# A change to a kernel

A Trainium2 kernel in raw Bass. Each change is traced through the code before it is run; then its result is given, and at the end why.

## The inputs

The reference program's inputs, by name, type and shape:

~~~text
x: float32 [64, 64, 128]
ctx_1024: float32 [64, 64, 128]
g_xattn: float32 [2]
g_ffn: float32 [2]
L0_xattn_Wq: float32 [128, 128]
L0_xattn_Wk: float32 [128, 128]
L0_xattn_Wv: float32 [128, 128]
L0_xattn_Wo: float32 [128, 128]
L0_ffn_ln1_w: float32 [2, 128]
L0_ffn_ln1_b: float32 [2, 128]
L0_ffn_ln2_w: float32 [2, 128]
L0_ffn_ln2_b: float32 [2, 128]
L0_ffn_wq: float32 [2, 128, 128]
L0_ffn_wk: float32 [2, 128, 128]
L0_ffn_wv: float32 [2, 128, 128]
L0_ffn_wo: float32 [2, 128, 128]
L0_ffn_bq: float32 [2, 128]
L0_ffn_bk: float32 [2, 128]
L0_ffn_bv: float32 [2, 128]
L0_ffn_bo: float32 [2, 128]
L0_ffn_gate_w: float32 [2, 128, 8]
L0_ffn_gate_b: float32 [2, 8]
L0_ffn_e_w1: float32 [2, 8, 128, 512]
L0_ffn_e_b1: float32 [2, 8, 512]
L0_ffn_e_w2: float32 [2, 8, 512, 128]
L0_ffn_e_b2: float32 [2, 8, 128]
L1_xattn_Wi_w: float32 [8, 384]
L1_xattn_Wi_b: float32 [8]
L1_xattn_Wf_w: float32 [8, 384]
L1_xattn_Wf_b: float32 [8]
L1_xattn_gn_w: float32 [128]
L1_xattn_gn_b: float32 [128]
L1_ffn_weight_int8: int8 [128, 128]
L1_ffn_weight_scale: float32 [128, 1]
L1_ffn_bias: float32 [128]
~~~

## The kernel

This version passes the check below. Parts that the changes do not touch are left out, as marked.

~~~python
from contextlib import ExitStack
import concourse.bass as bass
from concourse import mybir
P = 128
NSEQ, SEQ, D = 64, 64, 128
TOK = NSEQ * SEQ
NT = TOK // P
SPT = P // SEQ
HEADS, HD = 16, 8
MH, MHD = 8, 16
NE, DFF = 8, 512
CH = DFF // P
BLK = 512
NB = TOK // BLK
SUB = BLK // P
LAYERS = 2
L_SCORES, L_WEIGH, L_OUT = 4, 5, 7
VBUFS = 4
QT = 2
QW = QT * P
ITEMS = 2 * NSEQ
NPAIR = (ITEMS + NE) // 2
PLACES = 2 * NPAIR
EPS = 1e-5
NEG = -1e30
MAGIC = 12582912.0
ROW0_PAIRS = 3.0
F32 = mybir.dt.float32
BF16 = mybir.dt.bfloat16
I8 = mybir.dt.int8
U32 = mybir.dt.uint32
I32 = mybir.dt.int32
ALU = mybir.AluOpType
ACT = mybir.ActivationFunctionType
AXX = mybir.AxisListType.X
def seen(eng, sem, value):
# ... lines 37 to 42 stand in the diff
    return (t - par) * (each // 2) + each
def pipeline(eng, steps, n=NT, unroll=4):
    last = max(step[0] for step in steps)
    head = (last + unroll) // unroll * unroll
    def call(step, t, k):
        step[1](t, k % 2, *(k % buffers for buffers in step[2:]))
    for i in range(head):
        for step in steps:
            if i >= step[0]:
                call(step, i - step[0], i - step[0])
    with eng.Fori(head // unroll, n // unroll, 1) as turn:
        i0 = turn * unroll
        for u in range(unroll):
            for step in steps:
                call(step, i0 + (u - step[0]), u - step[0])
    for i in range(n, n + last):
        for step in steps:
            if i - step[0] < n:
                call(step, i - step[0], i - step[0])
def build(nc, A, out):
    with ExitStack() as ctx:
        def sb(name, shape, dt=F32):
            return ctx.enter_context(nc.sbuf_tensor(name, shape, dt))
        def psum(name, cols):
            return ctx.enter_context(nc.psum_tensor(name, [P, cols], F32))
        def sem(name):
            return ctx.enter_context(nc.semaphore(name))
        def tile(buf, t):
            return buf[:, bass.ds(t * P, P)]
        x_res = sb("x_res", [P, NT * D])
        inner = sb("inner", [P, NT * D])
        h_t = sb("h_t", [P, TOK])
        w12 = sb("w12", [P, 2 * NE * DFF])
        w1 = w12[:, 0:NE * DFF].rearrange("p (e n) -> p e n", e=NE)
        w2 = w12[:, NE * DFF:2 * NE * DFF].rearrange("p (e c d) -> p e c d", e=NE, c=CH)
        o_all = w12[:, 0:NT * MH * (MHD + 1)].rearrange("p (t h d) -> p t h d", t=NT, h=MH)
        wraw = sb("wraw", [P, 4, D])
        wx = sb("wx", [P, 4, D])
        wself = sb("wself", [P, LAYERS, 4, D])
        gatew = sb("gatew", [P, LAYERS, NE])
        vecs = sb("vecs", [78, D])
        vec_t = sb("vec_t", [P, 78])
        wg_raw = sb("wg_raw", [2 * MH, 3, D])
        wg_t = sb("wg_t", [P, 3, 2 * MH])
        w8 = sb("w8", [P, D // 4], I32)
        w8f = sb("w8f", [P, D])
        w8t = sb("w8t", [P, D], BF16)
        rows = sb("rows", [1, 1024])
        rowb = sb("rowb", [P, 5 * D + 16])
        tg = sb("tg", [P, 4])
        coef = sb("coef", [P, 4])
        b2src = sb("b2src", [3, NE, D])
        b2a = sb("b2a", [3, NE, D])
        b2hi = sb("b2hi", [3, NE, D], BF16)
        b2mid = sb("b2mid", [3, NE, D], BF16)
        b2lo = sb("b2lo", [3, NE, D], BF16)
        b2rows = sb("b2rows", [3, NE, SUB, D], BF16)
        ident = sb("ident", [P, P])
        identb = sb("identb", [P, P], BF16)
        ones_row = sb("ones_row", [1, P])
        ones3 = sb("ones3", [3, P], BF16)
        kmask = sb("kmask", [P, 8, SEQ])
        kmask4 = sb("kmask4", [P, 4, SEQ])
        vmask = sb("vmask", [P, SPT * HEADS, HD])
        vmask16 = sb("vmask16", [P, SPT * MH, MHD])
        causal = sb("causal", [P, 8, SEQ], BF16)
        block_ones = sb("block_ones", [P, P])
        block_tri = sb("block_tri", [P, P])
        delta = sb("delta", [P, MH, SEQ])
        row3 = sb("row3", [3, 3])
        iota8 = sb("iota8", [P, NT, NE])
        before = sb("before", [NSEQ, NSEQ])
        ones_seq = sb("ones_seq", [NSEQ, P])
        place_no = sb("place_no", [NSEQ, PLACES])
        pair_no = sb("pair_no", [1, NPAIR, NE])
        seq_col = sb("seq_col", [NSEQ, 1])
        b2w = sb("b2w", [NE, D])
        stats = sb("stats", [P, NT, 6])
        mean = sb("mean", [P, NT])
        half_gap = sb("half_gap", [P, NT])
# ... lines 123 to 137 left out
        vbd = sb("vbd", [P, VBUFS, SPT, HEADS, HD + 1])
        vbd16 = sb("vbd16", [P, 2, SPT, MH, MHD + 1])
        rowmax = sb("rowmax", [P, 2, HEADS])
        work = sb("work", [P, 2 * CH * BLK])
        shifted = work[:, 0:2048].rearrange("p (b n) -> p b n", b=2)
        probs = work[:, 2048:4096].rearrange("p (b n) -> p b n", b=2)
# ... lines 144 to 149 left out
        recip = sb("recip", [P, 2, HEADS])
# ... lines 151 to 186 left out
        ctil = probs[:, :, 512:1024]
# ... lines 188 to 196 left out
        ps_t = psum("ps_t", 1024)
        ps_o = psum("ps_o", 512)
        ps_x = psum("ps_x", 512)
# ... lines 200 to 203 left out
        bn_done stat_link vare_ready std_ready rstd_ready xn_ready xt_ready xts_ready ctx_used
        proj_ready qk_ready kbd_ready vbd_ready scores_ready max_ready shifted_ready probs_ready
        pt_ready pts_ready o_ready recip_ready y_ready yt_ready yts_ready outp_ready x_updated
# ... lines 207 to 210 left out
        csum_ps avec_ready adiag_ready a_ready d_ready ctil_ready qcopy_ready o_stored negmd_ready emd_ready
# ... lines 212 to 214 left out
        S = {n: sem(n) for n in names.split()}
# ... lines 216 to 219 left out
        ATT = {"x": 0, 0: NT, 1: 2 * NT, "m": 3 * NT}
        TB = {"x": 0, 0: NT, "p0": 2 * NT, 1: 3 * NT, "p1": 4 * NT, "m": 5 * NT}
        UPD = {"x": 0, 0: NT, 1: 2 * NT, "m": 3 * NT}
# ... lines 223 to 283 left out
        def _(sp):
            sp.dma_start(x_res[:, :].rearrange("p (t d) -> p t d", d=D), x_v).then_inc(S["x_loaded"], 16)
            for dst, src in small_loads[:N_WLOADS // 2]:
                sp.dma_start(dst, src).then_inc(S["weights_loaded"], 16)
            def ctx_load(base):
                def fn(t, par):
                    seen(sp, S["ctx_used"], base + t - 1)
                    sp.dma_start(ctx_in[:, par, :], ctx_v[bass.ds(t, 1), :, :].rearrange("a p d -> p (a d)")
                                 ).then_inc(ctx_loaded[par], 16)
# ... lines 293 to 323 left out
        def _(pool):
# ... lines 325 to 332 left out
            fresh(pool.memset(ident[:, :], 0.0))
            select(ident[:, :], [[-1, P]], 0, 1, ALU.not_equal, 1.0)
# ... lines 335 to 353 left out
            for buf, nh, hd in ((vbd, HEADS, HD), (vbd16, MH, MHD)):
# ... lines 355 to 376 left out
            fresh(pool.memset(before[:, :], 1.0))
            select(before[:, :], [[1, NSEQ]], -1, -1)
# ... lines 379 to 388 left out
            def kbd_step(base):
                def fn(t, par):
                    pool.wait_ge(S["qk_ready"], base + t + 1)
                    seen(pool, S["scores_ready"], base + t - 1)
                    for r in range(2):
                        i = pool.tensor_tensor(kbd[:, par, r * 4:(r + 1) * 4, :].rearrange("p a (b k) -> p (a b) k", k=SEQ),
                                               kts[:, par, r:r + 1, :].to_broadcast([P, 8, SEQ]),
                                               kmask[:, :, :], ALU.mult)
                    i.then_inc(S["kbd_ready"], 1)
                return fn
            def ht_step(base):
                def fn(t, par):
                    pool.wait_ge(S["xts_ready"], TB[base] + t + 1)
                    pool.tensor_copy(tile(h_t, t), xts[:, par, :]).then_inc(S["ht_stored"], 1)
# ... lines 403 to 417 left out
            def store_xct(t, par):
                pool.wait_ge(S["xts_ready"], TB["m"] + t + 1)
# ... lines 420 to 463 left out
        def _(act):
            for dst, src in small_loads[N_WLOADS // 2:]:
                act.dma_start(dst, src).then_inc(S["weights_loaded"], 16)
            k = [0]
            def copied(dst, src):
                k[0] += 1
                act.wait_ge(S["setup_t"], k[0])
                nc.scalar.copy(dst, src).then_inc(S["setup_copied"], 1)
            copied(wx[:, :, :].rearrange("p a d -> p (a d)"), ps_s[:, 0:4 * D])
            copied(vec_t[:, :], ps_t[:, 0:78])
            copied(vec2_t[:, :], ps_t[:, 512:520])
# ... lines 475 to 480 left out
            def evac_t(base, l, vk, both):
                def fn(t, par):
                    act.wait_ge(S["xt_ready"], TB[base] + t + 1)
                    if base in ("x", 0, 1):
                        seen(act, S["proj_ready"], ATT[base] + t - 1)
                    elif base == "m":
                        seen(act, S["gates_ps"], t - 1)
                        seen(act, S["xct_stored"], t - 1)
                    else:
                        seen(act, S["ht_stored"], int(base[1]) * NT + t - 1)
                        if base == "p0":
                            seen(act, S["logits_ps"], t - 1)
                    if base in (0, 1):
                        src = ps_x[:, 0:P].rearrange("p (s k) -> p s k", s=SPT)
                        for g in range(2):
                            i = nc.scalar.activation(kvt[:, par, :, g, :], src, ACT.Identity, bias=vec(vk + 1, l),
                                                     scale=vec(vk, l))
                    elif vk is None:
                        i = nc.scalar.copy(xts[:, par, :], ps_x[:, 0:P])
                    else:
                        i = nc.scalar.activation(xts[:, par, :], ps_x[:, 0:P], ACT.Identity,
                                                 bias=vec(vk + 1, l), scale=vec(vk, l))
                    if base == "x":
                        src = ps_x[:, P:2 * P].rearrange("p (s k) -> p s k", s=SPT)
                        for g in range(2):
                            i = nc.scalar.copy(kvt[:, par, :, g, :], src)
                    elif both:
                        i = nc.scalar.copy(cts[:, par, :], ps_x[:, P:2 * P])
                    i.then_inc(S["xts_ready"], 1)
                return fn
            def evac_qk(base, l):
                def fn(t, par):
                    act.wait_ge(S["proj_ready"], ATT[base] + t + 1)
                    seen(act, S["scores_ready"], ATT[base] + t - 1)
                    seen(act, S["kbd_ready"], ATT[base] + t - 1)
                    for g in range(SPT):
                        rows_ = slice(64 * g, 64 * g + 64)
                        cols_ = slice(SEQ * g, SEQ * g + SEQ)
                        if l is None:
                            nc.scalar.copy(qbd[rows_, par, :, cols_], ps_a[rows_, 0:P].rearrange("p (r k) -> p r k", r=2))
                        else:
                            for r in range(2):
                                nc.scalar.activation(qbd[rows_, par, r, cols_], ps_a[rows_, r * SEQ:(r + 1) * SEQ],
                                                     ACT.Identity, bias=qkbias(0, l, r, rows_))
                    if l is None:
                        i = nc.scalar.copy(kts[:, par, :, :], ps_a[:, P:2 * P].rearrange("p (r k) -> p r k", r=2))
                    else:
                        for r in range(2):
                            i = nc.scalar.activation(kts[:, par, r, :], ps_a[:, P + r * SEQ:P + (r + 1) * SEQ],
                                                     ACT.Identity, bias=qkbias(1, l, r, slice(0, P)))
                    i.then_inc(S["qk_ready"], 1)
                return fn
            def exp_step(base):
                def fn(t, par):
                    act.wait_ge(S["shifted_ready"], ATT[base] + t + 1)
                    seen(act, S["pt_ready"], ATT[base] + t - 1)
                    nc.scalar.activation(probs[:, par, :], shifted[:, par, :], ACT.Exp, scale=HD ** -0.5
                                         ).then_inc(S["probs_ready"], 1)
                return fn
            def evac_pt(base, width):
                def fn(t, par):
                    act.wait_ge(S["pt_ready"], ATT[base] + t + 1)
                    seen(act, S["o_ready"], ATT[base] + t - 1)
                    nc.scalar.copy(probs_t[:, par, 0:width], ps_t[:, 0:width]).then_inc(S["pts_ready"], 1)
                return fn
            def evac_yt(base, l):
                def fn(t, par):
                    act.wait_ge(S["yt_ready"], ATT[base] + t + 1)
                    seen(act, S["outp_ready"], ATT[base] + t - 1)
                    if l is None:
                        i = nc.scalar.copy(yts[:, par, :], ps_a[:, 0:P])
                    else:
                        i = nc.scalar.activation(yts[:, par, :], ps_a[:, 0:P], ACT.Identity, bias=vec(6, l))
                    i.then_inc(S["yts_ready"], 1)
                return fn
            def attention(base, l):
                pipeline(act, [(L_OUT, evac_yt(base, l)), (L_WEIGH, evac_pt(base, 1024)), (L_SCORES, exp_step(base)),
                               (1, evac_t(base, l, None if l is None else 0, l is None)), (2, evac_qk(base, l))])
            def gelu_block(l):
                def fn(b, par):
                    for e in range(NE):
                        for c in range(CH):
                            k = c + 1 + e * CH
                            act.wait_ge(S["hid_ready"], l * NB * NE * CH + b * (NE * CH) + k)
                            if c == 0:
                                seen(act, S["yexp_ready"], l * NB * NE + b * NE + (e - 1))
                            nc.scalar.activation(gel[:, e % 2, c, :], (ps_s, ps_t)[c // 2][:, (c % 2) * BLK:(c % 2 + 1) * BLK],
                                                 ACT.Gelu, bias=b1col(l, e, c)).then_inc(S["gelu_ready"], 1)
# ... lines 569 to 593 left out
                    i = nc.scalar.copy(hs[:, par, g * SEQ:(g + 1) * SEQ], h_t[:, bass.ds(q, SEQ)])
                i.then_inc(S["hs_ready"], 1)
            def pair_gelu(t, par):
                act.wait_ge(S["pair_hid"], t + 1)
                seen(act, S["pair_out"], t - 1)
                for c in range(CH):
                    i = nc.scalar.activation(gels[:, par, c * P:(c + 1) * P], ps_s3[:, par, c * P:(c + 1) * P],
                                             ACT.Gelu, bias=b1s[:, par, c:c + 1])
                i.then_inc(S["pair_gelu"], 1)
            act.wait_ge(S["tables_ready"], 1)
            act.wait_ge(S["ht_stored"], 2 * NT)
            pipeline(act, [(2, pair_gelu), (1, pair_rows)], NPAIR)
            row_std(6)
            pipeline(act, [(1, evac_t("m", None, None, True))])
            act.wait_ge(S["gate_link"], 1)
            nc.scalar.activation(gtmp[:, :, :], gtmp[:, :, :], ACT.Exp).then_inc(S["gexp_ready"], 1)
            act.wait_ge(S["gexp_ready"], 1)
            nc.scalar.activation(gtmp[:, :, :], gtmp[:, :, :], ACT.Ln, bias=1.0).then_inc(S["gln_ready"], 1)
            def query_copy(t, par):
                if isinstance(t, int) and t == 0:
                    act.wait_ge(S["xct_stored"], NT)
                seen(act, S["scores_ready"], ATT["m"] + t - 1)
                for g in range(SPT):
                    rows_ = slice(64 * g, 64 * g + 64)
                    i = nc.scalar.copy(qbd[rows_, par, :, SEQ * g:SEQ * g + SEQ],
                                       h_t[rows_, bass.ds(t * P, P)].rearrange("p (r k) -> p r k", r=2))
                i.then_inc(S["qcopy_ready"], 1)
            def decay_exp(t, par):
                act.wait_ge(S["shifted_ready"], ATT["m"] + t + 1)
                seen(act, S["ctil_ready"], t - 1)
                nc.scalar.activation(probs[:, par, 0:512], shifted[:, par, 0:512], ACT.Exp).then_inc(S["d_ready"], 1)
            def evac_ctil(t, par):
                act.wait_ge(S["pt_ready"], ATT["m"] + t + 1)
                seen(act, S["o_ready"], ATT["m"] + t - 1)
                nc.scalar.copy(probs_t[:, par, 0:512], (ps_a, ps_x)[par][:, :]).then_inc(S["pts_ready"], 1)
            def store_o(t, par):
                act.wait_ge(S["o_ready"], ATT["m"] + t + 1)
                bank = (ps_o, ps_v)[par]
                for s_ in range(SPT):
                    r_ = slice(64 * s_, 64 * s_ + 64)
                    at = s_ * MH * (MHD + 1)
                    i = nc.scalar.copy(w12[r_, bass.ds(t * (MH * (MHD + 1)), MH * (MHD + 1))],
                                       bank[r_, at:at + MH * (MHD + 1)])
                i.then_inc(S["o_stored"], 1)
            pipeline(act, [(8, store_o), (6, evac_ctil), (3, decay_exp), (2, query_copy)])
            act.wait_ge(S["negmd_ready"], 1)
            nc.scalar.activation(csum[:, :, :], csum[:, :, :], ACT.Exp, scale=-1.0).then_inc(S["emd_ready"], 1)
            act.wait_ge(S["gn_link"], GN_CENTRED)
            nc.scalar.activation(inner[:, :], h_t[:, :], ACT.Square).then_inc(S["square_ready"], 1)
            act.wait_ge(S["gve_ready"], 1)
            nc.scalar.activation(gtmp[:, :, :], lsig[:, :, :], ACT.Sqrt).then_inc(S["gstd_ready"], 1)
            row_std(7)
            act.wait_ge(S["amrow_ps"], 1)
            nc.scalar.copy(amrow[:, :], ps_a[0:1, 0:P]).then_inc(S["amrow_done"], 1)
            def unshift(t, par):
                act.wait_ge(S["qb_ready"], t + 1)
                seen(act, S["q8t_ps"], t - 1)
                nc.scalar.activation(q8[:, par, :], qb[:, par, :], ACT.Identity, bias=magic[:, :]
                                     ).then_inc(S["q8_ready"], 1)
            def evac_q8(t, par):
                act.wait_ge(S["q8t_ps"], t + 1)
                seen(act, S["acc8_ready"], t - 1)
                nc.scalar.copy(q8t[:, par, :], q8ps[par]).then_inc(S["q8t_ready"], 1)
            pipeline(act, [(3, evac_q8), (1, unshift)], NT // QT)
        @block.tensor
        def _(pe):
            pe.wait_ge(S["pool_const"], CONSTS[0])
            pe.wait_ge(S["weights_loaded"], 16 * N_WLOADS)
            def mm(o, a, b, start=True, stop=True):
                return nc.tensor.matmul(o, a, b, start=start, stop=stop, skip_group_check=True)
            for k in range(4):
                i = nc.tensor.transpose(ps_s[:, k * D:(k + 1) * D], wraw[:, k, :], ident[:, :])
            i.then_inc(S["setup_t"], 1)
            nc.tensor.transpose(ps_t[:, 0:78], vecs[:, :], ident[0:78, 0:78]).then_inc(S["setup_t"], 1)
            nc.tensor.transpose(ps_t[:, 512:520], vecs2[:, :], ident[0:8, 0:8]).then_inc(S["setup_t"], 1)
            for k in range(3):
                i = nc.tensor.transpose(ps_o[:, k * 16:(k + 1) * 16], wg_raw[:, k, :], ident[0:16, 0:16])
            i.then_inc(S["setup_t"], 1)
            mm(ps_a[:, 0:512], ones_row[:, :], rows[:, 0:512]).then_inc(S["setup_t"], 1)
            mm(ps_v[:, 0:12], ones_row[:, :], rows[:, 512:524]).then_inc(S["setup_t"], 1)
# ... lines 674 to 699 stand in the diff
                            for r in range(2):
# ... lines 701 to 714 stand in the diff
                        for r in range(2):
                            mm(ps_s3[:, r, :], identb[:, :], causal[:, :, :].rearrange("p a b -> p (a b)"),
                               True, False)
                    for r in range(2):
                        i = mm(ps_s3[:, r, :], qbd[:, par, r, :],
# ... lines 720 to 740 stand in the diff
                        a = 2 * j * (HD + 1)
                        i = mm(o[:, :, a:a + 2 * (HD + 1)], probs_t[:, par, j * P:(j + 1) * P],
                               vbd[:, slot, :, 2 * j:2 * j + 2, :].rearrange("p s h d -> p s (h d)"))
                    i.then_inc(S["o_ready"], 1)
                return fn
            def transpose_y(base):
# ... lines 747 to 760 stand in the diff
                        mm(ps_v[:, 0:D], yts[:, par, :], wself[:, l, 3, :], True, False)
                        i = mm(ps_v[:, 0:D], ones_row[:, :], rows[:, R_BO + l * D:R_BO + (l + 1) * D], False, True)
                    i.then_inc(S["outp_ready"], 1)
                return fn
# ... lines 765 to 773 stand in the diff
                mm(ps_a[:, 0:NE], xts[:, par, :], gatew[:, 0, :], True, False)
                mm(ps_a[:, 0:NE], ones_row[:, :], rows[:, R_GB0:R_GB0 + NE], False, True
                   ).then_inc(S["logits_ps"], 1)
            def expert_block(l):
                def hidden(b, e):
                    for c in range(CH):
                        seen(pe, S["gelu_ready"], l * NB * NE * CH + b * (NE * CH) + (e - 1) * CH + c + 1)
                        mm((ps_s, ps_t)[c // 2][:, (c % 2) * BLK:(c % 2 + 1) * BLK], w1[:, e, c * P:(c + 1) * P],
                           h_t[:, bass.ds(b * BLK, BLK)]).then_inc(S["hid_ready"], 1)
                def second(b, e):
                    bank = (ps_o, ps_v)[e % 2]
                    seen(pe, S["acc_ready"], l * NB * NE + b * NE + (e - 1))
                    mm(bank[:, :], ones3[:, :], b2rows[:, e, :, :].rearrange("p s d -> p (s d)"), True, False)
                    for c in range(CH):
                        pe.wait_ge(S["gelu_ready"], l * NB * NE * CH + b * (NE * CH) + e * CH + c + 1)
                        for s in range(SUB):
                            i = mm(bank[:, s * D:(s + 1) * D], gel[:, e % 2, c, s * P:(s + 1) * P],
                                   w2[:, e, c, :], False, c == CH - 1)
                    i.then_inc(S["yexp_ready"], 1)
                def fn(b, par):
                    hidden(b, 0)
                    for e in range(NE):
                        if e + 1 < NE:
                            hidden(b, e + 1)
                        second(b, e)
                return fn
            attention("x", None, CROSS)
            for l in range(LAYERS):
                attention(l, l, (SELF0, SELF1)[l])
                steps = [(1, transposes(f"p{l}", (PRE0, PRE1)[l]))]
                if l == 0:
                    steps.insert(0, (3, logits_step))
                pipeline(pe, steps)
                if l == 1:
                    pe.wait_ge(S["hmean_ready"], 1)
                    mm(ps_a[0:NSEQ, 0:NE], hmean[:, :], gatew[:, 1, :]).then_inc(S["seqlog_ready"], 1)
                    pe.wait_ge(S["route_link"], ROUTE_AT(1, ROUTE_COUNTS))
                    mm(ps_a[0:NSEQ, 0:NE], before[:, :], counts[:, :])
                    mm(ps_a[:, NE:2 * NE], ones_seq[:, :], counts[:, :]).then_inc(S["place_ps"], 1)
                    pe.wait_ge(S["route_link"], ROUTE_AT(1, ROUTE_LINKS[1]))
                    nc.tensor.transpose(ps_o[0:NE, 0:NSEQ], cw[0:NSEQ, 0, :], ident[0:NSEQ, 0:NSEQ]
                                        ).then_inc(S["place_ps"], 1)
                    pe.wait_ge(S["place_link"], 1)
                    mm(ps_v[:, 0:NSEQ], b2w[:, :], cw_t[:, :]).then_inc(S["place_ps"], 1)
                    pe.wait_ge(S["place_link"], PLACE_TABLES)
                    for v in range(2):
                        for k in range(2):
                            i = mm(ps_x[:, v * PLACES:(v + 1) * PLACES], ones_seq[:, :], at_place[:, v, k, :],
                                   k == 0, k == 1)
                    i.then_inc(S["place_ps"], 1)
                    break
                pe.wait_ge(S["ffn_w_loaded"], 16 * 5)
                pe.wait_ge(S["route_done"], 1)
                pe.wait_ge(S["ht_stored"], NT)
                fn = expert_block(l)
                fn(0, 0)
                with pe.Fori(1, NB, 1) as b:
                    fn(b, 0)
                pe.wait_ge(S["acc_ready"], NB * NE)
            def pair_hidden(t, par):
                pe.wait_ge(S["hs_ready"], t + 1)
                pe.wait_ge(S["w1s_ready"], t + 1)
                seen(pe, S["pair_gelu"], t - 1)
                for c in range(CH):
                    i = mm(ps_s3[:, par, c * P:(c + 1) * P], w1s[:, par, c * P:(c + 1) * P], hs[:, par, :])
                i.then_inc(S["pair_hid"], 1)
            def pair_second(t, par):
                pe.wait_ge(S["pair_gelu"], t + 1)
                pe.wait_ge(S["w2s_ready"], t + 1)
                seen(pe, S["pair_added"], 2 * (t - 1))
                for c in range(CH):
                    i = mm((ps_o, ps_v)[par][:, 0:P], w2s[:, par, c * D:(c + 1) * D], gels[:, par, c * P:(c + 1) * P],
                           c == 0, c == CH - 1)
                i.then_inc(S["pair_out"], 1)
            pe.wait_ge(S["tables_ready"], 1)
            pipeline(pe, [(1, pair_hidden), (2, pair_second)], NPAIR)
            pe.wait_ge(S["pair_added"], 2 * NPAIR)
            for b in range(NB):
                seen(pe, S["rows_added"], b - 1)
                for k in range(SUB):
                    c = (b * SUB + k) * P
                    i = nc.tensor.transpose(ps_s3[:, b % 2, k * P:(k + 1) * P], inner[:, c:c + P], ident[:, :])
                i.then_inc(S["rows_ps"], 1)
            def gates_step(t, par):
                pe.wait_ge(S["xts_ready"], TB["m"] + t + 1)
# ... lines 859 to 862 left out
            pipeline(pe, [(2, gates_step), (1, ctx_transpose("m")), (1, transposes("m", MLSTM))])
# ... lines 864 to 867 left out
            def decay_step(t, par):
                pe.wait_ge(S["adiag_ready"], t + 1)
                seen(pe, S["shifted_ready"], ATT["m"] + t - 1)
                a = ps_t[:, par * 512:(par + 1) * 512]
# ... lines 872 to 874 left out
            def scores16(t, par):
                pe.wait_ge(S["qcopy_ready"], t + 1)
                pe.wait_ge(S["kbd_ready"], ATT["m"] + t + 1)
                seen(pe, S["ctil_ready"], t)
# ... lines 879 to 882 left out
            def transpose_ctil(t, par):
                pe.wait_ge(S["ctil_ready"], t + 1)
                seen(pe, S["pts_ready"], ATT["m"] + t - 1)
                for j in range(MH // 2):
                    i = nc.tensor.transpose((ps_a, ps_x)[par][:, j * P:(j + 1) * P], ctil[:, par, j * P:(j + 1) * P],
                                            ident[:, :])
                i.then_inc(S["pt_ready"], 1)
            def weigh16(t, par):
                pe.wait_ge(S["pts_ready"], ATT["m"] + t + 1)
# ... lines 892 to 901 left out
            nc.tensor.transpose(ps_a[0:1, 0:P], amax[:, :], ident[:, :]).then_inc(S["amrow_ps"], 1)
# ... lines 903 to 919 left out
        def _(dve):
# ... lines 921 to 931 left out
            def sums_step(src, need=None, base=0):
                def sums(t, par):
                    if need:
                        dve.wait_ge(S[need], base + t + 1)
                    V.bn_stats(stats[:, bass.ds(t, 1), :].rearrange("p a s -> p (a s)"), tile(src, t)
# ... lines 937 to 957 left out
            def norm_step(src, base, tb):
                def fn(t, par):
                    seen(dve, S["xt_ready"], TB[tb] + t - 1)
                    V.tensor_scalar(xn[:, par, :], tile(src, t), mean[:, bass.ds(t, 1)], rstd[:, bass.ds(t, 1)],
                                    ALU.subtract, ALU.mult).then_inc(S["xn_ready"], 1)
                return fn
            def vbd_step(base):
                def fn(t, par, slot):
                    dve.wait_ge(S["proj_ready"], ATT[base] + t + 1)
                    seen(dve, S["o_ready"], ATT[base] + t + 1 - VBUFS)
                    V.tensor_tensor(vbd[:, slot, :, :, 0:HD].rearrange("p s h d -> p (s h) d"),
                                    ps_v[:, 0:2 * D].rearrange("p (n d) -> p n d", d=HD), vmask[:, :, :],
                                    ALU.mult).then_inc(S["vbd_ready"], 1)
                return fn
            def shift_step(base):
                def fn(t, par):
                    dve.wait_ge(S["scores_ready"], ATT[base] + t + 1)
                    s3 = ps_s[:, :].rearrange("p (h k) -> p h k", k=SEQ)
                    V.tensor_reduce(rowmax[:, par, :], s3, AXX, ALU.max).then_inc(S["max_ready"], 1)
                    dve.wait_ge(S["max_ready"], ATT[base] + t + 1)
                    seen(dve, S["probs_ready"], ATT[base] + t - 1)
                    V.tensor_tensor(shifted[:, par, :].rearrange("p (h k) -> p h k", k=SEQ), s3,
                                    rowmax[:, par, :].unsqueeze(2).to_broadcast([P, HEADS, SEQ]), ALU.subtract
                                    ).then_inc(S["shifted_ready"], 1)
                return fn
            def y_step(base):
                def fn(t, par):
                    dve.wait_ge(S["o_ready"], ATT[base] + t + 1)
                    seen(dve, S["yt_ready"], ATT[base] + t - 1)
                    o = ps_o[:, 0:SPT * HEADS * (HD + 1)].rearrange("p (s h d) -> p s h d", s=SPT, h=HEADS)
                    for s in range(SPT):
                        r = slice(64 * s, 64 * s + 64)
                        i = V.reciprocal(recip[r, par, :].unsqueeze(2), o[r, s, :, HD:HD + 1])
                    i.then_inc(S["recip_ready"], 1)
                    dve.wait_ge(S["recip_ready"], ATT[base] + t + 1)
                    for s in range(SPT):
                        r = slice(64 * s, 64 * s + 64)
                        i = V.tensor_tensor(y[r, par, :].rearrange("p (h d) -> p h d", d=HD), o[r, s, :, 0:HD],
                                            recip[r, par, :].unsqueeze(2).to_broadcast([64, HEADS, HD]), ALU.mult)
                    i.then_inc(S["y_ready"], 1)
                return fn
            def add_step(base, dst, scale):
                def fn(t, par):
                    dve.wait_ge(S["outp_ready"], ATT[base] + t + 1)
                    V.scalar_tensor_tensor(tile(dst, t), ps_v[:, 0:D], scale, tile(dst, t), ALU.mult, ALU.add
                                           ).then_inc(S["x_updated"], 1)
                return fn
            def attention(base, src, nbase, scale):
                row_stats(nbase // NT)
                pipeline(dve, [(L_OUT - 1, y_step(base)), (1, norm_step(src, nbase, base)), (L_SCORES, shift_step(base)),
                               (L_OUT, add_step(base, src, scale)), (2, vbd_step(base), VBUFS),
                               (L_OUT + 1, sums_step(src, "x_updated", UPD[base]))])
            def plain_norm(src, dst, base, sums_too):
                def fn(t, par):
                    V.tensor_scalar(tile(dst, t), tile(src, t), mean[:, bass.ds(t, 1)], rstd[:, bass.ds(t, 1)],
                                    ALU.subtract, ALU.mult).then_inc(S["xn_ready"], 1)
# ... lines 1014 to 1076 left out
                def fn(b, par):
                    for e in range(NE):
                        bank = (ps_o, ps_v)[e % 2]
                        dve.wait_ge(S["yexp_ready"], l * NB * NE + b * NE + (e + 1))
                        seen(dve, S["acc_ready"], l * NB * NE + b * NE + e)
                        for s in range(SUB):
                            t = b * SUB + s
                            i = V.scalar_tensor_tensor(tile(inner, t), bank[:, s * D:(s + 1) * D],
                                                       cw[:, bass.ds(t, 1), e], tile(inner, t), ALU.mult, ALU.add)
                        i.then_inc(S["acc_ready"], 1)
                    dve.wait_ge(S["acc_ready"], b * NE + NE)
                    for s in range(SUB):
                        sums_step(inner)(b * SUB + s, 0)
# ... lines 1090 to 1093 left out
            for l in range(LAYERS):
                attention(l, inner, (SELF0, SELF1)[l], 1.0)
                dve.wait_ge(S["x_updated"], UPD[l] + NT)
# ... lines 1097 to 1122 left out
            def make_tables():
# ... lines 1124 to 1133 left out
                for src, dst, d in ((upto_a, upto_b, 1), (upto_b, upto_a, 2), (upto_a, upto_b, 4)):
                    link(V.tensor_tensor(dst[:, NE:2 * NE], src[:, NE:2 * NE], src[:, NE - d:2 * NE - d], ALU.add))
# ... lines 1136 to 1196 left out
            def decay_shift(t, par):
                dve.wait_ge(S["a_ready"], t + 1)
                a3 = ps_t[:, par * 512:(par + 1) * 512].rearrange("p (h k) -> p h k", k=SEQ)
# ... lines 1200 to 1206 left out
            def ctil_step(t, par):
# ... lines 1208 to 1210 left out
                V.tensor_tensor(ctil[:, par, :].rearrange("p (r n) -> p r n", r=2), ps_s3[:, :, 0:4 * SEQ],
                                probs[:, par, 0:512].rearrange("p (r n) -> p r n", r=2), ALU.mult
                                ).then_inc(S["ctil_ready"], 1)
            pipeline(dve, [(4, ctil_step), (2, decay_shift)])
            def head_norms():
# ... lines 1216 to 1250 left out
                V.tensor_tensor(x3, x3, yt, ALU.add).then_inc(S["x_updated"], 1)
            head_norms()
            dve.wait_ge(S["x_updated"], UPD["m"] + 1)
# ... lines 1254 to 1306 left out
~~~

## The check

Each version is built for the chip and then run in the instruction-level simulator with its race detector on. The run must end, and the outputs must be finite and agree with the reference within bounds. A version can fail by a data race, a semaphore race, a deadlock, NaN or inf, wrong values, a read of memory that it has not written, or a refusal by the build. The simulator fills memory that was never written with NaN and refuses most reads of bytes that still belong to an earlier tile. The race detector takes semaphore waits and drains, with what follows from them, as order. Queue order serves between TensorE's matmuls and transposes, except in the row-tile case below; on another engine it does not order a compute instruction's write after an earlier compute instruction's read, whatever the distance. It also counts as data races, when nothing orders them, two engines on one PSUM bank and 32-partition quadrant, reads included; two matmuls from different row tiles of one tiling mode into one bank and quadrant; and two Pool instructions in which different Q7 cores both read or both write the same 16 partitions, the cores being counted from each operand's start partition. A wait on an engine's compute instruction covers its earlier compute instructions. Most reads of SBUF or PSUM bytes last written under another tensor's name are refused, padding included.

## Change 1, to the kernel above

~~~diff
--- before.py
+++ after.py
@@ -37,6 +37,9 @@
     if isinstance(value, int) and value <= 0:
         return
     eng.wait_ge(sem, value)
+def edge(eng, sem, value):
+    if isinstance(value, int):
+        seen(eng, sem, value)
 def capped(value, most):
     return min(value, most) if isinstance(value, int) else value
 def arrived(t, par, each):
@@ -674,26 +677,24 @@
             pe.wait_ge(S["dve_setup"], 1)
             nc.tensor.transpose(ps_x[:, 0:P], w8f[:, :], ident[:, :]).then_inc(S["setup_t"], 1)
             pe.wait_ge(S["setup_copied"], 8)
-            def ctx_transpose(base, before=None):
-                def fn(t, par):
-                    seen(pe, S["xts_ready"], TB[base] + t)
+            def ctx_transpose(base):
+                def fn(t, par):
                     pe.wait_ge(ctx_loaded[par], (8 * NT if base == "m" else 0) + arrived(t, par, 16))
-                    if before and not isinstance(t, int):
-                        before(t)
+                    edge(pe, S["xts_ready"], TB[base] + t)
                     nc.tensor.transpose(ps_x[:, P:2 * P], ctx_in[:, par, :], ident[:, :]).then_inc(S["ctx_used"], 1)
                 return fn
             def transposes(base, nbase):
                 def fn(t, par):
                     pe.wait_ge(S["xn_ready"], nbase + t + 1)
-                    seen(pe, S["xts_ready"], TB[base] + t)
+                    (seen if base in ("p0", "p1") else edge)(pe, S["xts_ready"], TB[base] + t)
                     nc.tensor.transpose(ps_x[:, 0:P], xn[:, par, :], ident[:, :]).then_inc(S["xt_ready"], 1)
                 return fn
             def project(base, l):
                 w = (lambda k: wx[:, k, :]) if l is None else (lambda k: wself[:, l, k, :])
                 def fn(t, par):
                     pe.wait_ge(S["xts_ready"], TB[base] + t + 1)
-                    seen(pe, S["yts_ready"], ATT[base] + t + 3 - L_OUT)
-                    seen(pe, S["qk_ready"], ATT[base] + t)
+                    edge(pe, S["yts_ready"], ATT[base] + t + 3 - L_OUT)
+                    edge(pe, S["qk_ready"], ATT[base] + t)
                     for k in range(2):
                         for g in range(SPT):
                             src = xts[:, par, g * SEQ:(g + 1) * SEQ] if k == 0 and l is None else kvt[:, par, g, 0, :]
@@ -701,14 +702,14 @@
                                 at = k * P + r * SEQ
                                 mm(ps_a[g * 64:(g + 1) * 64, at:at + SEQ], w(k)[:, r * 64:(r + 1) * 64], src)
                     seen(pe, S["x_updated"], UPD[base] + t + 3 - L_OUT)
-                    seen(pe, S["vbd_ready"], ATT[base] + t)
+                    edge(pe, S["vbd_ready"], ATT[base] + t)
                     for g in range(SPT):
                         i = mm(ps_v[:, g * D:(g + 1) * D], kvt[:, par, g, :, :].rearrange("p a k -> p (a k)"), w(2))
                     i.then_inc(S["proj_ready"], 1)
                 return fn
             def scores(base, masked):
                 def fn(t, par):
-                    pe.wait_ge(S["qk_ready"], ATT[base] + t + 1)
+                    edge(pe, S["qk_ready"], ATT[base] + t + 1)
                     pe.wait_ge(S["kbd_ready"], ATT[base] + t + 1)
                     seen(pe, S["shifted_ready"], ATT[base] + t)
                     if masked:
@@ -720,21 +721,18 @@
                                kbd[:, par, r * 4:(r + 1) * 4, :].rearrange("p a k -> p (a k)"), not masked, True)
                     i.then_inc(S["scores_ready"], 1)
                 return fn
-            def transpose_probs(base, n, src):
-                def fn(t, par):
-                    if base == "m":
-                        pe.wait_ge(S["ctil_ready"], t + 1)
-                    else:
-                        pe.wait_ge(S["probs_ready"], ATT[base] + t + 1)
-                    seen(pe, S["pts_ready"], ATT[base] + t)
-                    for j in range(n):
-                        i = nc.tensor.transpose(ps_t[:, j * P:(j + 1) * P], src[:, par, j * P:(j + 1) * P], ident[:, :])
+            def transpose_probs(base):
+                def fn(t, par):
+                    pe.wait_ge(S["probs_ready"], ATT[base] + t + 1)
+                    edge(pe, S["pts_ready"], ATT[base] + t)
+                    for j in range(HEADS // 2):
+                        i = nc.tensor.transpose(ps_t[:, j * P:(j + 1) * P], probs[:, par, j * P:(j + 1) * P], ident[:, :])
                     i.then_inc(S["pt_ready"], 1)
                 return fn
             def weigh(base):
                 def fn(t, par, slot):
                     pe.wait_ge(S["pts_ready"], ATT[base] + t + 1)
-                    pe.wait_ge(S["vbd_ready"], ATT[base] + t + 1)
+                    edge(pe, S["vbd_ready"], ATT[base] + t + 1)
                     seen(pe, S["y_ready"], ATT[base] + t)
                     o = ps_o[:, 0:SPT * HEADS * (HD + 1)].rearrange("p (s n) -> p s n", s=SPT)
                     for j in range(HEADS // 2):
@@ -747,14 +745,14 @@
                 def fn(t, par):
                     pe.wait_ge(S["y_ready"], ATT[base] + t + 1)
                     pe.wait_ge(S["qk_ready"], ATT[base] + capped(t + L_OUT - 2, NT))
-                    seen(pe, S["yts_ready"], ATT[base] + t)
+                    edge(pe, S["yts_ready"], ATT[base] + t)
                     nc.tensor.transpose(ps_a[:, 0:P], y[:, par, :], ident[:, :]).then_inc(S["yt_ready"], 1)
                 return fn
             def out_project(base, l):
                 def fn(t, par):
                     pe.wait_ge(S["yts_ready"], ATT[base] + t + 1)
                     pe.wait_ge(S["vbd_ready"], ATT[base] + capped(t + L_OUT - 2, NT))
-                    seen(pe, S["x_updated"], UPD[base] + t)
+                    edge(pe, S["x_updated"], UPD[base] + t)
                     if l is None:
                         i = mm(ps_v[:, 0:D], yts[:, par, :], wx[:, 3, :])
                     else:
@@ -765,9 +763,9 @@
             def attention(base, l, nbase):
                 early = [] if l is not None else [(1, ctx_transpose(base))]
                 pipeline(pe, [(L_SCORES, scores(base, l is not None)), (L_OUT, transpose_y(base)),
-                              (L_WEIGH, transpose_probs(base, HEADS // 2, probs)), (L_OUT, out_project(base, l))]
-                             + early + [(1, transposes(base, nbase)), (2, project(base, l)),
-                                        (L_WEIGH, weigh(base), VBUFS)])
+                              (L_WEIGH, transpose_probs(base)), (L_OUT, out_project(base, l))]
+                             + [(2, project(base, l))] + early + [(1, transposes(base, nbase)),
+                                                                  (L_WEIGH, weigh(base), VBUFS)])
             def logits_step(t, par):
                 pe.wait_ge(S["xts_ready"], TB["p0"] + t + 1)
                 seen(pe, S["logits_sb"], t)
~~~

### Trace

1. Hunks in order.
- `edge` added: it waits only when `value` is a Python int.
- `ctx_transpose`: `before` removed; the `xts_ready` wait (ps_x) becomes `edge` and moves after the `ctx_loaded` wait.
- `transposes`: the `xts_ready` wait becomes `edge`, except for p0/p1.
- `project`: `yts_ready` and `qk_ready` (ps_a), then `vbd_ready` (ps_v), become `edge`.
- `scores`: `qk_ready` (qbd) becomes `edge`.
- `transpose_probs`: the "m" form is dropped; `pts_ready` (ps_t) becomes `edge`.
- `weigh`: `vbd_ready` (vbd) becomes `edge`.
- `transpose_y`: `yts_ready` (ps_a) becomes `edge`. `out_project`: `x_updated` (ps_v) becomes `edge`.
- `attention`: `project` moves ahead of `ctx_transpose` and `transposes`.

2. Where the waits vanish. With last = 7 and unroll = 4, head = 11 // 4 * 4 = 8. Iterations 0..7 and 32..38 pass ints, so every `edge` still waits there. `Fori(2, 8)` covers i = 8..31 with register values, and all `edge` waits disappear. The new order at i is: scores(i-4), transpose_y(i-7), transpose_probs(i-5), out_project(i-7), project(i-2), ctx_transpose(i-1), transposes(i-1), weigh(i-5). Counts below are relative to the base.

3. Can transposes(i-1) overwrite ps_x while ACT still reads it? The lost wait is `xts_ready` >= i-1, meaning evac_t(i-2) is done. project(i-2), now ahead on PE, keeps `pe.wait_ge(S["xts_ready"], TB[base] + t + 1)`, which is i-1. At i = 8 it waits for 7, and transposes(7) needs 7; at i = 31 both are 30. The move of `project` supplies the order, for ctx_transpose too. A passed wait on the PE stream holds back all later PE instructions.

4. The same helpers outside attention. Pass "m" runs `(2, gates_step), (1, ctx_transpose("m")), (1, transposes("m", MLSTM))`. There last = 2, head = 4, and the loop starts at i = 4. gates_step(i-2) waits `xts_ready` >= TB["m"] + i-1, exactly what both transposes need. In p0, only logits_step(i-3) precedes, after transposes have already issued in p0's ordering or with a count of i-2, one short. There the conditional picks `seen`, so the wait stays. p1 has no companion step at all and also picks `seen`. The printed "m" call passes no `before`, so that removal changes nothing there.

5. A correction to step 4's wording: in p0, logits_step is inserted first, so it does precede transposes; its count i-2 is still one short of i-1. The retained `seen` is therefore necessary and present.

6. project(i-2) writing ps_a: two readers.
- evac_yt(i-7) reads `ps_a[:, 0:P]`; the lost count is t+3-7 = i-6. out_project(i-7), earlier in the same iteration, waits `yts_ready` >= i-7+1 = i-6. At i = 8 that is 2 on both sides.
- evac_qk(i-3) reads columns 0:2P; the lost count is i-2. transpose_y(i-7) waits `qk_ready` >= `capped(t + L_OUT - 2, NT)` = i-2, and `capped` returns a register value unchanged. At i = 8: 6 against 6; at i = 31: 29 against 29.

7. project writing ps_v. vbd_step(i-3) must have finished reading it: the lost count is i-2. out_project(i-7) waits `vbd_ready` >= i-7+5 = i-2. add_step(i-7) also reads ps_v, and `seen(pe, S["x_updated"], UPD[base] + t + 3 - L_OUT)` survives with i-6.

8. Does out_project(i-7) overwrite ps_v before add_step(i-8) has read it? The lost count is i-7. project(i-3) in the previous iteration waits `x_updated` >= (i-3)-4 = i-7. The first trip is the delicate one: at i = 8 the count is 1, and the predecessor is project(5) in the int prologue at i = 7, waiting for UPD + 1. That is positive even for UPD["x"] = 0, so `seen` does not skip it. The value is reachable, since out_project(0) was issued just before at i = 7.

9. transpose_y(i-7) over evac_yt(i-8): the lost count is `yts_ready` >= i-7. out_project(i-8), one iteration back, waited for i-7. At i = 8, out_project(0) at i = 7 waited for 1. Its `y_ready` wait for the data is untouched.

10. scores(i-4) reading qbd written by evac_qk(i-4): the lost count is i-3. transpose_y(i-8) in the previous iteration waited `qk_ready` >= i-8+5 = i-3; at i = 8, transpose_y(0) waited for 5. The `kbd_ready` wait gives it again, because `kbd_step` waits on `qk_ready` first.

11. transpose_probs(i-5) over evac_pt(i-6) in ps_t: the lost count is i-5. weigh(i-6) in the previous iteration waits `pts_ready` >= i-5. At i = 8, weigh(2) at i = 7 waited for 3 and transpose_probs(3) needs 3. `probs_ready` is still waited on. The "m" pass defines its own `transpose_ctil`; its pipeline call is left out, so nothing is claimed about it.

12. weigh(i-5) reading its vbd slot written by DVE: the lost count is i-4. out_project(i-7) in the same iteration waited for i-2, which is stronger. Slot reuse in vbd_step depends on `o_ready`, unchanged.

13. Did another engine lean on the old order? Previously `proj_ready` for i-2 also covered transposes(i-1). evac_t waits on `xt_ready` for ps_x, norm_step waits on `xt_ready` before reusing xn, and ctx_load waits on `ctx_used` before reusing ctx_in. None uses `proj_ready` for those bytes. `xt_ready` still covers ctx_transpose, because ctx_transpose precedes transposes on PE. evac_t's reuse of kvt/xts par waits `proj_ready` >= t-1, covering project(t-2).

14. Can the move deadlock? project(i-2) needs evac_t(i-2), fed by transposes(i-2) from the previous iteration. It also needs add_step(i-7), which sits on DVE behind y_step(i-6), norm(i-1) and shift(i-4). y_step needs weigh(i-6) from before; norm needs `xt_ready` >= i-2, already issued; shift needs scores(i-4), issued earlier in this iteration. None needs transposes(i-1). In the prologue at i = 2, project(0) needs `xts_ready` 1, from transposes(0) at i = 1. In the tail at i = 33, project(31) needs 32, from transposes(31) at i = 32.

15. Operands, shapes and banks are unchanged: HEADS // 2 = 8 transposes from `probs`, as passed before. No new row tiling arises.

16. Every dropped loop wait has an equal or stronger wait ahead on the same queue, and the boundaries keep theirs. The riskiest access is transposes(i-1) writing ps_x beside evac_t(i-2); it is closed by project's `pe.wait_ge(S["xts_ready"], TB[base] + t + 1)`, now ahead of it. The forecast is a pass.

Verdict before the run: it passes the check (chance of passing: 95 in 100).

### Result

The version passed the check.

## Why change 1 passed

A near version failed with a data race:

~~~text
PsumBankConflict: PSUM bank conflict (core 0): PE WRITE(ps_x) and the earlier Activation READ(ps_x) both use PSUM bank 5, partitions 0-31, and nothing orders them: the earlier instruction is Activation instruction #676 and engine PE is only synchronized with Activation instructions through #675.
Prior Instruction I-2035 : ACT Activation wait:S[logits_ps]>=R[Activation_tmp_2031] out=[dt.float32@xts_set:[[256, 128], [1, 128]]] in=[dt.float32@ps_x_set:[[512, 128], [1, 128]], dt.float32@vec_t_set+6:[[78, 128], [1, 1]], dt.float32@vec_t_set+4:[[78, 128], [1, 1]], 0] func=ActivationFunctionType.Identity  update:S[xts_ready]++1
[cut]
~~~

From that version to this one:

~~~diff
--- before.py
+++ after.py
@@ -687,5 +687,5 @@
                 def fn(t, par):
                     pe.wait_ge(S["xn_ready"], nbase + t + 1)
-                    (seen if base == "p1" else edge)(pe, S["xts_ready"], TB[base] + t)
+                    (seen if base in ("p0", "p1") else edge)(pe, S["xts_ready"], TB[base] + t)
                     nc.tensor.transpose(ps_x[:, 0:P], xn[:, par, :], ident[:, :]).then_inc(S["xt_ready"], 1)
                 return fn
~~~

The weak place is `ps_x`, the one bank that every `transposes` call writes. PE may write tile i-1 there only when ACT has read tile i-2, that is at `xts_ready` >= TB + i-1.

`edge` drops that wait for register counts, so an earlier PE wait must carry it:
- In attention, `project(i-2)` now stands ahead of `ctx_transpose` and `transposes`, and its `pe.wait_ge(S["xts_ready"], TB[base] + t + 1)` gives i-1.
- In pass "m", `gates_step(i-2)` gives the same count.
- In p0, `logits_step(i-3)` gives only i-2, one short.
- p1 has no companion step.

Hence `(seen if base in ("p0", "p1") else edge)`.

The near version left p0 on `edge`. Its message fits exactly: a PE write of `ps_x` against an ACT Identity read that waits on `logits_ps`, which only the p0 evacuation does. PE was synchronized through #675 while the read was #676.

The deciding rule comes from the check and the message: two engines on one bank and quadrant need a semaphore order. The Trainium skill's PSUM page says such a pair raises a collision error on trn2 when the accesses coincide.

The trace in hindsight. The forecast was right. Steps 3 to 5 decided it: attention is covered by `project`, and p0 needs the retained wait because `logits_step` supplies i-2 against i-1.

Step 4 is false in "after transposes have already issued in p0's ordering": `steps.insert(0, (3, logits_step))` puts it first, as step 5 corrects. The other wait counts recompute correctly, among them 29 against 29 at i = 31 and 1 for `x_updated` at i = 8.

The pass settles in the simulator the deadlock doubt of step 14 and the coverage in steps 6 to 12. Step 11 rightly left the unprinted pipeline call around `transpose_ctil` unclaimed.

To carry over. When waits are dropped from a loop because another step's wait on the same in-order queue covers them, recompute that step's count in every pipeline that uses the helper. A companion step one stage later, or none at all, can leave the count short.
